# A change to a kernel

A Trainium2 kernel in raw Bass. Each change is traced through the code before it is run; then its result is given, and at the end why.

## The inputs

From the reference program:

~~~python
kernel_name = 'mk_cond_resid_d2_seqx_r2_80887e'
_drawn_inputs = setup_inputs
def setup_inputs(seed: int=0):
    np.random.seed(seed)
    _w = jnp.asarray
    def _rec_inputs():
        import jax
        import jax.numpy as jnp
        _rk = jax.random.key(seed)
        x = 0.5 + 0.2887 * jax.random.normal(jax.random.fold_in(_rk, 1), (2, 2048, 512), jnp.float32)
        _lenS = 2048 - jax.random.randint(jax.random.fold_in(_rk, 7), (2,), 0, max(1, 2048 // 4) + 1, jnp.int32)
        _lenS2 = 2048 - jax.random.randint(jax.random.fold_in(_rk, 8), (2,), 0, max(1, 2048 // 4) + 1, jnp.int32)
        condB_zX = jax.random.uniform(jax.random.fold_in(_rk, 11), (2,), jnp.float32, 0.0, 0.983423)
        condB_zY = jax.random.uniform(jax.random.fold_in(_rk, 12), (2,), jnp.float32, 0.0, 0.979075)
        condB_zR = jax.random.uniform(jax.random.fold_in(_rk, 13), (2,), jnp.float32, 0.0, 0.9968)
        itok_B_0_2 = jax.random.randint(jax.random.fold_in(_rk, 14), (2,), 0, 3, jnp.int32)
        return (x, condB_zX, condB_zY, condB_zR, itok_B_0_2)
    x, condB_zX, condB_zY, condB_zR, itok_B_0_2 = _rec_inputs()
    def _L0_cond_setup():
        import jax, jax.numpy as jnp
        import numpy as np
        key = jax.random.key(seed)
        k1, k2, k3, k4 = jax.random.split(key, 4)
        B, H, W = (64, 512, 512)
        return {'y': jax.random.uniform(k1, (B, H, W), dtype=jnp.float32), 'zX': jax.random.uniform(k2, (B, 1), dtype=jnp.float32), 'zY': jax.random.uniform(k3, (B, 1), dtype=jnp.float32), 'zR': jax.random.uniform(k4, (B, 1), dtype=jnp.float32), 'dx': 1, 'dy': 1}
    _L0_cond_all = _L0_cond_setup()
    _L0_cond_in = {k: v for k, v in _L0_cond_all.items() if k in ()}
    del _L0_cond_all
    def _L1_cond_setup():
        import jax, jax.numpy as jnp
        import numpy as np
        NEG_INF = -1e+30
        key = jax.random.key(seed)
        k1, k2, k3, k4, k5 = jax.random.split(key, 5)
        B, S, D, A = (16, 512, 512, 128)
        hidden = jax.random.normal(k1, (B, S, D), dtype=jnp.float32)
        W1 = jax.random.normal(k2, (D, A), dtype=jnp.float32) / np.sqrt(D)
        b1 = jax.random.normal(k3, (A,), dtype=jnp.float32) * 0.01
        v = jax.random.normal(k4, (A,), dtype=jnp.float32) / np.sqrt(A)
        prompt_type_ids = jax.random.randint(k5, (B,), 0, 3, dtype=jnp.int32)
        return {'hidden': hidden, 'W1': W1, 'b1': b1, 'v': v, 'prompt_type_ids': prompt_type_ids}
    _L1_cond_all = _L1_cond_setup()
    _L1_cond_in = {k: v for k, v in _L1_cond_all.items() if k in ('W1', 'b1', 'v')}
    del _L1_cond_all
    return {'x': x, 'condB_zX': condB_zX, 'condB_zY': condB_zY, 'condB_zR': condB_zR, 'itok_B_0_2': itok_B_0_2, 'L1_cond_W1': _L1_cond_in['W1'], 'L1_cond_b1': _L1_cond_in['b1'], 'L1_cond_v': _L1_cond_in['v']}
def setup_inputs(seed=0):
    import zlib
    import numpy as np
    out = dict(_drawn_inputs(seed))
    spreads = {}
    factors = {}
    for name, (base, spread) in spreads.items():
        noise = np.random.default_rng([zlib.crc32(name.encode()), seed]).standard_normal(out[name].shape)
        drawn = base * np.exp(spread * noise) if base else spread * noise
        out[name] = jnp.asarray(drawn.astype(out[name].dtype))
    for name, factor in factors.items():
        out[name] = (out[name] * factor).astype(out[name].dtype)
    return out
~~~

## The kernel

This version passes the check below. Parts that the changes do not touch are left out, as marked.

~~~python
from contextlib import ExitStack
import concourse.bass as bass
from concourse import mybir
NB = 2
S = 2048
D = 512
A = 128
P = 128
DC = D // P
R = P - 2
KG = 8
GB = 4
FULL = 2 * KG
REST = S - FULL * R
HALF = P // 2
PAIRS = NB * KG + 1
LAST = NB * FULL
TILES = LAST + 1
BIG = 1.0e30
V_MAX = 20.0
CLAMP = 80.0
XS = 4
OS = 6
SINGLE = 28
WHOLE = 5
TYPES = 3
HALVES = (slice(0, D // 2), slice(D // 2, D))
ORDER = (0, 2, 1, 3)
FIRST = 1
ASIDE = (3,) + tuple(range(5, 17))
def build(nc, x, zX, zY, zR, itok, W1, b1, v, out):
    f32, i32 = mybir.dt.float32, mybir.dt.int32
    ALU, ACT = mybir.AluOpType, mybir.ActivationFunctionType
    ctx = ExitStack()
    with ctx:
        def sb(name, shape, dt=f32):
            return ctx.enter_context(nc.sbuf_tensor(name, shape, dt))
        def pb(name, shape):
            return ctx.enter_context(nc.psum_tensor(name, shape, f32))
        def sem(name):
            return ctx.enter_context(nc.semaphore(name))
        X1 = sb("X1", [P, TILES, D])
        xin3 = sb("xin3", [P, XS * 2 * 3 * D])
        x3 = xin3[:, :].rearrange("p (s h q d) -> p s h q d", s=XS, h=2, q=3)
        xin = x3[:, :, :, 1, :]
        XT = sb("XT", [P, S])[:, :]
        lr = sb("lr", [P, 3, 2, D])
        sq = sb("sq", [P, 3, 2, D])
        x1T = sb("x1T", [P, 2, DC, GB * P])
        outs = sb("outs", [P, OS, D])
        hT = sb("hT", [A, GB * P])
        hTz = sb("hTz", [A, P])
        M4 = sb("M4", [P, 2, GB, P])
        Mz = sb("Mz", [P, P])
        ident = sb("ident", [P, P])
        offd = sb("offd", [P, P])
        tri = sb("tri", [P, 3, P])
        maskT = sb("maskT", [P, 2, P])
        triC = sb("triC", [P, P])
        onesC = sb("onesC", [P, 2, P])
        scl = sb("scl", [P, 2])
        nscl = sb("nscl", [P, 2])
        bia = sb("bia", [P, 2])
        W1s = sb("W1s", [P, DC, A])
        vb = sb("vb", [A, 2])
        vabs = sb("vabs", [A, 1])
        z = sb("z", [P, 3, 3])
        cdia = sb("cdia", [P, 3])
        off = sb("off", [P, 2])
        nzR = sb("nzR", [P, 3])
        one = sb("one", [P, 1])
        spare = sb("spare", [P, 1])
        cnti = sb("cnti", [P, FULL + 2], i32)
        cnt = sb("cnt", [P, FULL + 2])
        e = sb("e", [P, TILES])
        sc = sb("sc", [P, LAST])
        cs = sb("cs", [P, NB, FULL + 1])
        fac = sb("fac", [P, TILES])
        ti = sb("ti", [1, NB], i32)
        tfrow = sb("tfrow", [1, NB])
        tf = sb("tf", [P, NB])
        t = sb("t", [P, 3, NB])
        allow = sb("allow", [P, 3, NB])
        pen = sb("pen", [P, 3, NB])
        cslope = sb("cslope", [P, NB])
        cbase = sb("cbase", [P, NB])
        f = sb("f", [P, 2])
        fasti = sb("fasti", [P, 1], i32)
        srow = xin3[:, 4 * S:5 * S]
        w0 = xin3[:, 5 * S:6 * S]
# ... lines 91 to 96 left out
        ab = xin3[:, 0:4 * S].rearrange("p (q l) -> p q l", q=4)
        mF = sb("mF", [P, R + FULL * R])
        mB = sb("mB", [P, S + 1])
        nat = outs[:, 0:4, :].rearrange("p (h a) (k d) -> p h (a k) d", h=2, d=P)
        natm = outs[:, 4, 0:P]
        xps = pb("xps", [P, 2, D])
        tps = pb("tps", [P, 2, D])
        U = pb("U", [P, 2, D])
        hps = pb("hps", [P, D])
        sps = pb("sps", [P, D])
        LC, LN = 64, 128
        unit = hTz[0:1, :]
        zrows = XT[:, S // 2:S // 2 + 2 * P]
        zrow = zrows[0:1, 0:3 * NB].rearrange("o (q n) -> o q n", n=NB)
        rows = M4[0:1, 1, 0:2, :]
        zall, col = sps[:, 256:262], sps[:, 268:270]
        zwide = sps[:, 256:256 + 2 * P]
        total, tall = sps[:, 264:265], sps[:, 265:267]
        LT = 272
# ... lines 116 to 173 left out
        s_sc = sem("s_sc")
        s_M = sem("s_M")
        s_cs = sem("s_cs")
        s_tot = sem("s_tot")
        s_row = sem("s_row")
        s_L = sem("s_L")
        s_lc = sem("s_lc")
        s_Lz = sem("s_Lz")
        s_f = sem("s_f")
        s_c = sem("s_c")
        s_cz = sem("s_cz")
        s_cy = sem("s_cy")
        s_Uy = sem("s_Uy")
        s_U = sem("s_U")
        s_o = sem("s_o")
        s_store = [sem(f"s_store{k}") for k in range(OS // 2)]
        s_dve = sem("s_dve")
        s_dg = [sem(f"s_dg{n}") for n in range(NB)]
        s_arg = [sem(f"s_arg{n}") for n in range(NB)]
        s_exp = [sem(f"s_exp{n}") for n in range(NB)]
        s_nat = [sem(f"s_nat{n}") for n in range(NB)]
        s_gst = [sem(f"s_gst{n}") for n in range(NB)]
        block = ctx.enter_context(nc.Block())
        def tiles_of(p):
            return (2 * p,) if p == PAIRS - 1 else (2 * p, 2 * p + 1)
        def kind(p):
            return 2 if p == PAIRS - 1 else p % 2
        def turned_as(i):
            return (i + FIRST) % 2 if i < 2 else i
        def group(k):
            return tuple(range(GB * k, GB * k + GB))
        def in_order(j):
            return LAST if j == LAST else GB * (j // GB) + ORDER[j % GB]
        def place(i):
            k, b = divmod(i, GB)
            return b // 2, R * (2 * k + b % 2)
        def bank(j):
            if j in (LAST - 4, LAST - 3):
                return xps[:, j % 2, :]
            return U[:, j % 2, :]
        def scored(k):
            return sps[:, 0:GB] if k == 0 else hps[:, 0:GB]
        def carried(j):
            i = in_order(j)
            n, r = place(i)
            if r == R * (FULL - 1):
                return HALF * n, LAST
            return 0, i + 1 if i % 2 == 0 else i + GB - 1
        def aside(p):
            return sum(q <= p for q in ASIDE)
        def inside(p):
            return p + 1 - aside(p)
        def home(p):
            return U if p in (1, 3, 5) else xps
        def gone(p):
            return {1: 0, 2: 1, 3: 2, 4: 3, 5: 4, 6: 5}.get(p, p)
        def loads_of(p, h):
            if p == PAIRS - 1:
                return 8 if h == 0 else 0
            if p >= NB:
                return 1 if h == 0 else 0
            return 1
        def loaded(p, h):
            return 16 * sum(loads_of(q, h) for q in range(p % XS, p + 1, XS))
        def stored(q):
            return 16 * sum(1 for j in range(TILES) if j // 2 % 3 == q and (j >= SINGLE or j % 2 == 0)) + (16 if LAST // 2 % 3 == q else 0)
        @block.sync
        def _(sp):
            def load(p):
                to, done = xin[:, p % XS, :, :], s_x[p % XS]
                if p >= XS:
                    q = p - XS
                    sp.wait_ge(s_lr, q + 1)
                    sp.wait_ge(s_side, q + 2)
                    if q in ASIDE:
                        sp.wait_ge(s_ux, aside(q))
                        sp.wait_ge(s_ud, aside(q))
                    else:
                        sp.wait_ge(s_sq, inside(q))
                        sp.wait_ge(s_A, inside(q))
                if p == PAIRS - 1:
                    load_last()
                    return
                if p >= WHOLE:
                    n, r = place(2 * p)
                    rows_of_three = bass.AP(tensor=x.tensor, offset=(n * S + r - 2) * D, ap=[[D, P], [R * D, 2], [1, 3 * D]])
                    sp.dma_start(x3[:, p % XS, :, :, :].rearrange("p h q d -> p h (q d)"), rows_of_three).then_inc(done[0], 16)
                    return
                if p >= NB:
                    n, r = place(2 * p)
                    rows_of_one = bass.AP(tensor=x.tensor, offset=(n * S + r - 1) * D, ap=[[D, P], [R * D, 2], [1, D]])
                    sp.dma_start(to, rows_of_one).then_inc(done[0], 16)
                    return
                for h in (FIRST, 1 - FIRST):
                    if p == 0 and h != FIRST:
                        load_coefficients()
                    n, r = place(2 * p + h)
                    up = 2 if r == 0 else 0
                    sp.dma_start(to[up:P, h, :], x[n, r - 1 + up:r - 1 + P, :]).then_inc(done[h], 16)
            def load_coefficients():
                sp.wait_ge(s_zset, 1)
                sp.dma_start(zrow[:, 1, :], zY.rearrange("(o n) -> o n", o=1)).then_inc(s_small, 16)
                sp.dma_start(zrow[:, 2, :], zR.rearrange("(o n) -> o n", o=1)).then_inc(s_small, 16)
            def load_last():
                done = s_x[(PAIRS - 1) % XS][0]
                to = x3[:, (PAIRS - 1) % XS, 0, :, :]
                for n in range(NB):
                    at = HALF * n
                    for q in range(3):
                        up = REST + 1 if q < 2 else REST
                        sp.dma_start(to[at:at + up, q, :], x[n, S - REST - 2 + q:S - REST - 2 + q + up, :]).then_inc(done, 16)
                    sp.dma_start(to[at + REST:at + REST + 1, 2, :], x[n, S - 2:S - 1, :]).then_inc(done, 16)
            def load_near():
                p = 3
                n, r = place(2 * p)
                for q in (0, 2):
                    rows_of_two = bass.AP(tensor=x.tensor, offset=(n * S + r - 2 + q) * D, ap=[[D, P], [R * D, 2], [1, D]])
                    sp.dma_start(x3[:, p, :, q, :], rows_of_two).then_inc(s_near, 16)
            def store(j):
                n, r = place(in_order(j))
                sp.wait_ge(s_o, j + 2)
                both = out[:, r:r + R, :].rearrange("n r d -> r n d")
                sp.dma_start(both, outs[1:R + 1, j % OS:j % OS + 2, :]).then_inc(s_store[j // 2 % 3], 16)
            def store_single(j):
                src, done = outs[:, j % OS, :], s_store[j // 2 % 3]
                sp.wait_ge(s_o, TILES + 1 if j == LAST else j + 1)
                if j == LAST:
                    sp.dma_start(out[0, S - REST:S, :], src[1:REST + 1, :]).then_inc(done, 16)
                else:
                    n, r = place(in_order(j))
                    sp.dma_start(out[n, r:r + R, :], src[1:R + 1, :]).then_inc(done, 16)
            load(0)
            load(1)
            load(2)
            load(3)
            sp.dma_start(W1s[:, :, :], W1.rearrange("(c p) a -> p c a", p=P)).then_inc(s_w, 16)
            load_near()
            for p in range(4, 2 * XS - 1):
                load(p)
            for k in range(KG):
                j = GB * (k - 1)
                for h in range(2):
# ... lines 316 to 318 left out
                    if k >= 1:
                        store(j + 2 * h)
            for j in range(SINGLE, TILES):
                store_single(j)
            for q in range(OS // 2):
                sp.wait_ge(s_store[q], stored(q))
            sp.wait_ge(s_touch, 32)
        def x_there(eng, p, h):
            if loads_of(p, h) > 0:
                eng.wait_ge(s_x[p % XS][h], loaded(p, h))
            if p < NB and h == 0:
                eng.wait_ge(s_edge, 32)
        @block.scalar
        def _(act):
# ... lines 333 to 342 left out
            def sides(p, hs):
                act_to, act_from = lr[:, p % 3, hs, 0:D:D - 1], xin[:, p % XS, hs, 1:D - 1:D - 3]
                nc.scalar.activation(act_to, act_from, ACT.Copy, scale=2.0).then_inc(s_side, 1)
            def squared_first():
                act.wait_ge(s_off, 1)
                nc.scalar.activation(cdia[:, 0:2], off[:, :], ACT.Identity, bias=one[:, 0:1]).then_inc(s_dia, 1)
                for h, s_done in ((FIRST, s_sq0), (1 - FIRST, s_sq)):
                    x_there(act, 0, h)
                    nc.scalar.activation(sq[:, 0, h, :], xin[:, 0, h, :], ACT.Square).then_inc(s_done, 1)
                    sides(0, slice(h, h + 1))
            def squared(p):
                w = len(tiles_of(p))
                for h in range(w):
                    x_there(act, p, h)
                if p >= 3:
                    act.wait_ge(s_ev, p - 2)
                nc.scalar.activation(sq[:, p % 3, 0:w, :], xin[:, p % XS, 0:w, :], ACT.Square).then_inc(s_sq, 1)
                sides(p, slice(0, w))
            def factor_of_x(p):
                n, w = kind(p), len(tiles_of(p))
                for h in range(w):
                    x_there(act, p, h)
                act.wait_ge(s_ev, gone(p))
                if n == 2:
                    act.wait_ge(s_cz2, 4)
                else:
                    act.wait_ge(s_tri, 2)
                nc.scalar.activation(home(p)[:, 0:w, :], xin[:, p % XS, 0:w, :], ACT.Identity,
                                     bias=cdia[:, n:n + 1], scale=nzR[:, n:n + 1]).then_inc(s_u, 1)
                sides(p, slice(0, w))
            def keep_x1T(i):
                k = i // GB
                b = i - GB * k
                act.wait_ge(s_T, turned_as(i) + 1)
                if k >= 2:
                    act.wait_ge(s_h, k)
                nc.scalar.activation(x1T[:, k % 2, :, b * P:(b + 1) * P],
                                     tps[:, i % 2, :].rearrange("p (c t) -> p c t", c=DC), ACT.Copy).then_inc(s_xT, 1)
            def tanh(k):
                act.wait_ge(s_h, k + 2)
                if k >= 1:
                    act.wait_ge(s_s, k)
                if k == 0:
                    act.wait_ge(s_vb, 1)
                nc.scalar.activation(hT[:, :], hps[:, :], ACT.Tanh, bias=vb[:, 1:2]).then_inc(s_hT, 1)
            def tanh_last():
                act.wait_ge(s_hz, 1)
                nc.scalar.activation(hTz[:, :], xps[:, 0, 0:P], ACT.Tanh, bias=vb[:, 1:2]).then_inc(s_hzT, 1)
            def exp(k):
                i = GB * k
                act.wait_ge(s_s, k + 1)
                if k == 0:
                    act.wait_ge(s_bia, 2)
                nc.scalar.activation(e[:, i:i + GB], scored(k), ACT.Exp,
                                     bias=bia[:, 0:1], scale=scl[:, 0:1]).then_inc(s_e, 1)
            def keep_scores(k):
                i = GB * k
                act.wait_ge(s_s, k + 1)
                nc.scalar.activation(sc[:, i:i + GB], scored(k), ACT.Copy).then_inc(s_sc, 1)
            def exp_last():
                act.wait_ge(s_s, KG + 1)
                nc.scalar.activation(e[:, LAST:TILES], sps[:, LAST:TILES], ACT.Exp,
                                     bias=bia[:, 1:2], scale=scl[:, 1:2]).then_inc(s_e, 1)
            def weights(k, which=range(GB)):
                act.wait_ge(s_e, k + 1)
                if k >= 2:
                    act.wait_ge(s_U, GB * (k - 1))
                if k == 0:
                    act.wait_ge(s_msk, 2)
                for m in which:
                    i = in_order(GB * k + m)
                    nc.scalar.activation(M4[:, k % 2, i - GB * k, :], maskT[:, 0, :], ACT.Copy, scale=e[:, i:i + 1]).then_inc(s_M, 1)
            def weights_last():
                act.wait_ge(s_e, KG + 1)
                nc.scalar.activation(Mz[:, :], maskT[:, 1, :], ACT.Copy, scale=e[:, LAST:TILES]).then_inc(s_M, 1)
            def total_as_row(k):
                i = GB * k
                act.wait_ge(s_tot, k + 1)
                act.wait_ge(s_M, GB * k + GB)
                nc.scalar.activation(e[0:1, i:i + GB], sps[0:1, LT + i:LT + i + GB], ACT.Copy).then_inc(s_row, 1)
            def counted(k):
                act.wait_ge(s_L, k + 1)
                for h in range(2):
                    i = GB * k + h
                    nc.scalar.activation(sps[:, LN + i:LN + i + 3:2], sps[:, LC + i:LC + i + 3:2], ACT.Copy,
                                         scale=cnt[:, 2 * k + h:2 * k + h + 1]).then_inc(s_lc, 1)
            def carry(j):
                at, to = carried(j)
                act.wait_ge(s_U, j + 1)
                act.wait_ge(s_T, to + 1)
                nc.scalar.activation(X1[at:at + 1, to, :], bank(j)[0:1, :], ACT.Copy).then_inc(s_cz, 1)
            def carry_last():
                at, to = carried(LAST - 1)
                act.wait_ge(s_U, LAST)
                act.wait_ge(s_T, to + 1)
                for cols in HALVES:
                    nc.scalar.activation(X1[at:at + 1, to, cols], bank(LAST - 1)[0:1, cols], ACT.Copy).then_inc(s_cy, 1)
            def columns():
                act.wait_ge(s_col, 1)
                nc.scalar.activation(vb[:, :], col, ACT.Copy).then_inc(s_vb, 1)
                nc.scalar.activation(vabs[:, :], col[:, 0:1], ACT.Abs).then_inc(s_vabs, 1)
                act.wait_ge(s_ti, 16)
                nc.scalar.activation(tfrow[:, :], ti[:, :], ACT.Copy).then_inc(s_tf, 1)
            def masks():
                act.wait_ge(s_sel, 1)
                other = maskT[0:HALF, 1, HALF:P]
                nc.scalar.activation(other, other, ACT.Copy, scale=0.0).then_inc(s_mk, 1)
                act.wait_ge(s_mk, 1)
                nc.scalar.activation(triC[:, :], maskT[:, 1, :], ACT.Copy).then_inc(s_mk, 1)
                act.wait_ge(s_mk, 2)
                for to in (triC[0:1, 1:P], triC[HALF:HALF + 1, HALF + 1:P]):
                    nc.scalar.activation(to, to, ACT.Copy, scale=0.0).then_inc(s_mk, 1)
                nc.scalar.activation(maskT[:, 0, 0:1], scl[:, 0:1], ACT.Copy).then_inc(s_mk, 1)
                act.wait_ge(s_mk, 5)
                nc.scalar.activation(maskT[0:1, 0, 0:1], one[0:1, 0:1], ACT.Copy).then_inc(s_msk, 1)
            def first_carries():
                for n in range(NB):
                    i = 2 * n
                    act.wait_ge(s_T, turned_as(i) + 1)
                    nc.scalar.activation(X1[0:1, i, :], one[0:1, 0:1].to_broadcast([1, D]), ACT.Copy, scale=0.0).then_inc(s_c, 1)
            def halves():
                act.wait_ge(s_tri, 2)
                each = zall.rearrange("p (q n) -> p q n", n=NB)
                for n in range(NB):
                    half = slice(HALF * n, HALF * (n + 1))
                    nc.scalar.activation(z[half, :, 2:3], each[half, :, n:n + 1], ACT.Copy).then_inc(s_zlast, 1)
            def halves_taken():
                act.wait_ge(s_zlast, 2)
                to = cdia[:, 2:3]
                nc.scalar.activation(nzR[:, 2:3], z[:, 2, 2:3], ACT.Copy, scale=-1.0).then_inc(s_cz2, 1)
                nc.scalar.activation(to, z[:, 0, 2:3], ACT.Identity, bias=one[:, 0:1], scale=-2.0).then_inc(s_cz2, 1)
                act.wait_ge(s_cz2, 2)
                nc.scalar.activation(spare[:, :], z[:, 1, 2:3], ACT.Identity, bias=to, scale=-2.0).then_inc(s_cz2, 1)
                act.wait_ge(s_cz2, 3)
                nc.scalar.activation(to, z[:, 2, 2:3], ACT.Identity, bias=spare[:, 0:1], scale=1.0).then_inc(s_cz2, 1)
            def biases():
                act.wait_ge(s_v1, 1)
                act.wait_ge(s_nscl, 1)
                for q in range(2):
                    nc.scalar.activation(bia[:, q:q + 1], total, ACT.Copy, scale=nscl[:, q:q + 1]).then_inc(s_bia, 1)
            squared_first()
            act.dma_start(ti[:, :], itok.rearrange("(o n) -> o n", o=1)).then_inc(s_ti, 16)
# ... lines 485 to 499 left out
            act.wait_ge(s_scl, 1)
            nc.scalar.activation(nscl[:, :], scl[:, :], ACT.Copy, scale=-1.0).then_inc(s_nscl, 1)
            for i in (4, 5):
                keep_x1T(i)
# ... lines 504 to 507 left out
                keep_x1T(i)
            exp(0)
            keep_scores(0)
            weights(0)
            factor_of_x(6)
            first_carries()
            for k in range(1, KG):
                j = GB * (k - 1)
                tanh(k)
                total_as_row(k - 1)
                if k + 1 < KG:
                    for i in group(k + 1)[0:2]:
                        keep_x1T(i)
                else:
                    keep_x1T(LAST)
                counted(k - 1)
                carry(j)
                if k == KG - 1:
                    tanh_last()
                carry(j + 1)
                if 2 <= k < KG - 1:
                    factor_of_x(2 * k + 4)
                exp(k)
                if k + 1 < KG:
                    keep_scores(k)
                    for i in group(k + 1)[2:4]:
                        keep_x1T(i)
                    carry(j + 2)
                    carry(j + 3)
                    if k == 4:
                        halves_taken()
                    if k > 1:
                        weights(k)
                    if 2 * k + 5 < PAIRS:
                        factor_of_x(2 * k + 5)
                    if k == 1:
                        weights(k)
                else:
                    exp_last()
                    weights(k, (0, 1))
                    carry(j + 2)
                    weights(k, (2,))
                    carry(j + 3)
                    weights(k, (3,))
                    total_as_row(k)
            weights_last()
            keep_scores(KG - 1)
            for j in range(GB * (KG - 1), LAST - 1):
                carry(j)
            carry_last()
            act.wait_ge(s_o, TILES + 1)
            act.dma_start(out[1, S - REST:S, :], outs[HALF + 1:HALF + REST + 1, LAST % OS, :]).then_inc(s_store[LAST // 2 % 3], 16)
            act.wait_ge(s_fast, 1)
            short = act.value_load(fasti[0:1, 0:1])
            with act.If(short == 0):
                for n in range(NB):
                    act.wait_ge(s_arg[n], 1)
                    nc.scalar.activation(ab[:, :, :], ab[:, :, :], ACT.Exp).then_inc(s_exp[n], 1)
                    for q, w in enumerate((w0, w1, w2)):
                        act.wait_ge(s_arg[n], 2)
                        nc.scalar.activation(w, w, ACT.Exp).then_inc(s_exp[n], 1)
                    for q in range(OS // 2):
                        act.wait_ge(s_store[q], stored(q))
                    for c in range(DC):
                        act.wait_ge(s_nat[n], c + 1)
                        cols = slice(c * P, (c + 1) * P)
                        where = out[n, 0:FULL * R, :].rearrange("(k h q) d -> q h k d", h=2, q=R)
                        for h in range(2):
                            act.dma_start(where[:, h, :, cols], nat[1:R + 1, h, :, :]).then_inc(s_gst[n], 16)
# ... lines 577 to 582 left out
        def _(pool):
            seq = [0]
            def link(ins):
                seq[0] += 1
                ins.then_inc(s_pool, 1)
                pool.wait_ge(s_pool, seq[0])
            def left_right_first():
                src, to = xin[:, 0, :, :], lr[:, 0, :, :]
                for h, s_done in ((FIRST, s_lr0), (1 - FIRST, s_lr)):
                    x_there(pool, 0, h)
                    pool.tensor_tensor(to[:, h, 1:D - 1], src[:, h, 0:D - 2], src[:, h, 2:D], ALU.add).then_inc(s_done, 1)
            def left_right(p):
                w = len(tiles_of(p))
                src, to = xin[:, p % XS, 0:w, :], lr[:, p % 3, 0:w, :]
                for h in range(w):
                    x_there(pool, p, h)
                if p >= 3:
                    pool.wait_ge(s_ev, p - 2)
                pool.tensor_tensor(to[:, :, 1:D - 1], src[:, :, 0:D - 2], src[:, :, 2:D], ALU.add).then_inc(s_lr, 1)
            def left_right_second():
                src, to = xin[:, 1, :, :], lr[:, 1, :, :]
                for h in (FIRST, 1 - FIRST):
                    x_there(pool, 1, h)
                    last = pool.tensor_tensor(to[:, h, 1:D - 1], src[:, h, 0:D - 2], src[:, h, 2:D], ALU.add)
                last.then_inc(s_lr, 1)
            def above_below(p):
                w = len(tiles_of(p))
                if p < WHOLE:
                    pool.wait_ge(s_near, 32)
                else:
                    x_there(pool, p, 0)
                pool.wait_ge(s_ev, p - 2)
                pool.tensor_tensor(sq[:, p % 3, 0:w, :], x3[:, p % XS, 0:w, 0, :], x3[:, p % XS, 0:w, 2, :], ALU.add).then_inc(s_ud, 1)
            def local(p):
                left_right(p)
                if p in ASIDE:
                    above_below(p)
# ... lines 620 to 622 left out
            pool.wait_ge(s_set, 1)
            link(pool.affine_select(out=ident[:, :], in_=ident[:, :], compare_op=ALU.not_equal, fill=1.0, base=0,
                                    pattern=[[-1, P]], channel_multiplier=1))
            pool.wait_ge(s_set, 2)
# ... lines 627 to 633 left out
            link(pool.memset(scl[0:1, 0:1], 0.0))
            link(pool.iota(cnti[:, 0:FULL], pattern=[[R, FULL]], base=0, channel_multiplier=1))
            link(pool.iota(cnti[:, FULL:FULL + 2], pattern=[[-HALF, 2]], base=FULL * R, channel_multiplier=1))
            pool.nop().then_inc(s_pat, 1)
            def selected():
                pool.wait_ge(s_set, 3)
                for q in range(2):
                    link(pool.affine_select(out=maskT[:, q, :], in_=maskT[:, q, :], compare_op=ALU.is_ge, fill=0.0, base=0,
                                            pattern=[[1, P]], channel_multiplier=-1))
                pool.nop().then_inc(s_sel, 1)
            def sums(k):
                for h in range(2):
                    pool.wait_ge(s_e, k + 1)
                    pool.wait_ge(s_cs, 2 * k + h + 1)
                    q = 2 * k + h
                    pool.tensor_tensor(cs[:, :, q + 1], cs[:, :, q], e[:, GB * k + h:GB * k + h + 3:2], ALU.add).then_inc(s_cs, 1)
            left_right_first()
            selected()
            left_right_second()
            for p in range(2, 5):
                local(p)
            local(5)
            left_right(6)
            sums(0)
            above_below(6)
            for k in range(1, KG):
                if 2 * k + 5 < PAIRS:
                    local(2 * k + 5)
                sums(k)
                if 2 * k + 6 < PAIRS:
                    local(2 * k + 6)
        @block.vector
        def _(dve):
            vec = nc.vector
            def chain(s):
                seq = [0]
                def link(ins):
                    seq[0] += 1
                    ins.then_inc(s, 1)
                    dve.wait_ge(s, seq[0])
                return link
            link = chain(s_dve)
            glink = [chain(s) for s in s_dg]
            def settings():
                vec.memset(zrows, 0.0).then_inc(s_zset, 1)
                vec.memset(ident[:, :], 0.0).then_inc(s_set, 1)
                vec.memset(offd[:, :], 0.0).then_inc(s_set, 1)
                vec.memset(maskT[:, :, :], 1.0).then_inc(s_set, 1)
                link(vec.memset(scl[:, 1:2], 0.0))
                for n in range(NB):
                    link(vec.memset(scl[HALF * n:HALF * n + REST, 1:2], 1.0))
                    link(vec.memset(scl[HALF * n:HALF * n + 1, 1:2], 0.0))
                    link(vec.memset(scl[HALF * n + REST:HALF * n + REST + 1, 1:2], 1.0))
                link(vec.memset(onesC[:, :, :], 0.0))
                vec.memset(cs[:, :, 0:1], 0.0).then_inc(s_cs, 1)
            def counts():
                dve.wait_ge(s_pat, 1)
                vec.nop().then_inc(s_scl, 1)
                for q, (a, b) in enumerate(((1, HALF), (HALF + 1, P))):
                    link(vec.tensor_copy(onesC[:, q, a:b], scl[:, 0:1].to_broadcast([P, b - a])))
                link(vec.tensor_copy(cnt[:, :], cnti[:, :]))
                link(vec.tensor_copy(cnt[HALF:P, FULL:FULL + 1], cnt[HALF:P, FULL + 1:FULL + 2]))
                vec.memset(cnt[0:1, :], 1.0).then_inc(s_msk, 1)
            def constants():
                dve.wait_ge(s_zall, 1)
                vec.tensor_copy(z[:, :, 0:2], zall.rearrange("p (q n) -> p q n", n=NB)).then_inc(s_z, 1)
                dve.wait_ge(s_z, 1)
                link(vec.scalar_tensor_tensor(out=off[:, :], in0=zall[:, 0:2], scalar=-2.0, in1=z[:, 2, 0:2], op0=ALU.mult, op1=ALU.add))
                vec.scalar_tensor_tensor(out=off[:, :], in0=zall[:, 2:4], scalar=-2.0, in1=off[:, :],
                                         op0=ALU.mult, op1=ALU.add).then_inc(s_off, 1)
                dve.wait_ge(s_off, 1)
                dve.wait_ge(s_con, 1)
            def tridiagonal(n):
                by = U[:, 0, n * P:(n + 1) * P]
                if n == 0:
                    link(vec.scalar_tensor_tensor(out=by, in0=ident[:, :], scalar=off[:, n:n + 1], in1=ident[:, :],
                                                  op0=ALU.mult, op1=ALU.add))
                else:
                    dve.wait_ge(s_dia, 1)
                    link(vec.tensor_scalar(by, ident[:, :], cdia[:, n:n + 1], None, ALU.mult))
                vec.scalar_tensor_tensor(out=tri[:, n, :], in0=offd[:, :], scalar=z[:, 1, n:n + 1], in1=by,
                                         op0=ALU.mult, op1=ALU.add).then_inc(s_tri, 1)
            def evict_first():
                for h, s_in, s_two, s_sum, s_part, s_done in ((FIRST, s_A0, s_sq0, s_lr0, s_sqd0, s_ev0),
                                                              (1 - FIRST, s_A, s_sq, s_lr, s_sqd, s_ev)):
                    dve.wait_ge(s_in, 1)
                    dve.wait_ge(s_two, 1)
                    vec.scalar_tensor_tensor(out=xps[:, h, :], in0=sq[:, 0, h, :], scalar=nzR[:, 0:1], in1=xps[:, h, :],
                                             op0=ALU.mult, op1=ALU.add).then_inc(s_part, 1)
                    dve.wait_ge(s_part, 1)
                    dve.wait_ge(s_sum, 1)
                    dve.wait_ge(s_side, turned_as(h) + 1)
                    vec.scalar_tensor_tensor(out=X1[:, h, :], in0=lr[:, 0, h, :], scalar=z[:, 0, 0:1], in1=xps[:, h, :],
                                             op0=ALU.mult, op1=ALU.add).then_inc(s_done, 1)
            def evict_begin(p):
                w, n, to = len(tiles_of(p)), kind(p), home(p)[:, 0:len(tiles_of(p)), :]
                dve.wait_ge(s_u, aside(p))
                if n == 2:
                    dve.wait_ge(s_cz2, 4)
                vec.tensor_tensor(to, to, xin[:, p % XS, 0:w, :], ALU.mult).then_inc(s_ux, 1)
                m = aside(p)
                dve.wait_ge(s_ux, m)
                dve.wait_ge(s_ud, m)
                vec.scalar_tensor_tensor(out=to, in0=sq[:, p % 3, 0:w, :], scalar=z[:, 1, n:n + 1], in1=to,
                                         op0=ALU.mult, op1=ALU.add).then_inc(s_vert, 1)
# ... lines 739 to 756 left out
            def decision():
                dve.wait_ge(s_v1, 1)
                dve.wait_ge(s_ty, 1)
                vec.tensor_copy(tf[:, :], tall).then_inc(s_tok, 1)
                link(vec.tensor_scalar(f[:, 0:1], tall[:, 0:1], 0.0, None, ALU.is_equal))
                link(vec.tensor_scalar(f[:, 1:2], tall[:, 1:2], 0.0, f[:, 0:1], ALU.is_equal, ALU.mult))
                vec.tensor_scalar(fasti[:, :], total, V_MAX, f[:, 1:2], ALU.is_le, ALU.mult).then_inc(s_fast, 1)
# ... lines 764 to 776 left out
            def factors(k):
                i = GB * k
                if k == KG - 1:
                    dve.wait_ge(s_L, KG)
                    count = cnt[:, 2 * k:2 * k + 2].rearrange("p (o h) -> p o h", o=1).to_broadcast([P, NB, 2])
                    vec.tensor_tensor(sps[:, LN + i:LN + i + GB].rearrange("p (n h) -> p n h", n=NB),
                                      sps[:, LC + i:LC + i + GB].rearrange("p (n h) -> p n h", n=NB), count, ALU.mult).then_inc(s_lc, 2)
                dve.wait_ge(s_lc, 2 * k + 2)
                vec.reciprocal(fac[:, i:i + GB], sps[:, LN + i:LN + i + GB]).then_inc(s_f, 1)
            def factors_last():
                dve.wait_ge(s_Lz, 1)
                vec.tensor_tensor(sps[:, LN + LAST:LN + TILES], sps[:, LC + LAST:LC + TILES], cnt[:, FULL:FULL + 1], ALU.mult).then_inc(s_lc, 1)
                dve.wait_ge(s_lc, 2 * KG + 1)
                vec.reciprocal(fac[:, LAST:TILES], sps[:, LN + LAST:LN + TILES]).then_inc(s_f, 1)
            def output(j):
                i = in_order(j)
                dve.wait_ge(s_U, j + 1)
                dve.wait_ge(s_f, j // GB + 1)
                if j >= OS:
                    dve.wait_ge(s_store[j // 2 % 3], 16 * (j // OS))
                if j < LAST - 1:
                    dve.wait_ge(s_cz, j + 1)
                else:
                    dve.wait_ge(s_cy, 2)
                vec.scalar_tensor_tensor(out=outs[:, j % OS, :], in0=bank(j), scalar=fac[:, i:i + 1], in1=X1[:, i, :],
                                         op0=ALU.mult, op1=ALU.add).then_inc(s_o, 1)
            def output_last():
                to = outs[:, LAST % OS, :]
                dve.wait_ge(s_f, KG + 1)
                dve.wait_ge(s_store[LAST // 2 % 3], 16 * (LAST // OS))
                for h, cols in enumerate(HALVES):
                    dve.wait_ge(s_Uy, h + 1)
                    vec.scalar_tensor_tensor(out=to[:, cols], in0=tps[:, h, 0:D // 2], scalar=fac[:, LAST:TILES], in1=X1[:, LAST, cols],
                                             op0=ALU.mult, op1=ALU.add).then_inc(s_o, 1)
            def middle(j):
                output(j)
                output(j + 1)
            def ending():
                factors(KG - 2)
                middle(GB * (KG - 2))
                middle(GB * (KG - 2) + 2)
                factors(KG - 1)
                for j in range(GB * (KG - 1), LAST):
                    output(j)
                factors_last()
                output_last()
            settings()
            constants()
            tridiagonal(0)
            link(vec.tensor_scalar(nzR[:, 0:2], zall[:, 4:6], -1.0, None, ALU.mult))
            counts()
            tridiagonal(1)
# ... lines 829 to 844 left out
            def general(n):
# ... lines 846 to 864 left out
                def score_columns(h):
                    lk(vec.tensor_copy(wide, col[:, :, 2 * n + h:2 * n + h + 1].to_broadcast([P, KG, P])))
                    return wide
# ... lines 868 to 905 left out
                for q in range(OS // 2):
                    dve.wait_ge(s_store[q], stored(q))
                tiles = X1[:, 0:LAST, :].rearrange("p (k b) d -> p k b d", b=GB)
                for c in range(DC):
# ... lines 910 to 951 left out
        def _(pe):
            mm = nc.tensor.matmul
            def stencil_first():
                pe.wait_ge(s_tri, 1)
                for h, s_done in ((FIRST, s_A0), (1 - FIRST, s_A)):
                    x_there(pe, 0, h)
                    mm(xps[:, h, :], tri[:, 0, :], xin[:, 0, h, :], start=True, stop=True).then_inc(s_done, 1)
            def stencil(p):
                n = kind(p)
                pe.wait_ge(s_tri, max(n + 1, 2))
                if gone(p) >= 1:
                    pe.wait_ge(s_ev, gone(p))
                for h in (range(len(tiles_of(p))) if p != 1 else (FIRST, 1 - FIRST)):
                    x_there(pe, p, h)
                    last = mm(home(p)[:, h, :], tri[:, n, :], xin[:, p % XS, h, :], start=True, stop=True)
                last.then_inc(s_A, 1)
            def turn(i):
                if i == FIRST:
                    pe.wait_ge(s_ev0, 1)
                else:
                    pe.wait_ge(s_ev, i // 2 + 1)
                if i >= 2:
                    pe.wait_ge(s_xT, turned_as(i - 2) + 1)
                for c in range(DC):
                    last = nc.tensor.transpose(tps[:, i % 2, c * P:(c + 1) * P], X1[:, i, c * P:(c + 1) * P], ident[:, :])
                last.then_inc(s_T, 1)
            def w1_product(k, part=slice(0, GB * P)):
                pe.wait_ge(s_xT, GB * k + part.stop // P)
                if k >= 2:
                    pe.wait_ge(s_sc, k)
                elif k == 1:
                    pe.wait_ge(s_hT, 1)
                else:
                    pe.wait_ge(s_w, 16)
                for c in range(DC):
                    last = mm(hps[:, part], W1s[:, c, :], x1T[:, k % 2, c, part], start=(c == 0), stop=(c == DC - 1))
                last.then_inc(s_h, 1)
            def w1_last():
                pe.wait_ge(s_xT, TILES)
                pe.wait_ge(s_ev, PAIRS)
                for c in range(DC):
                    last = mm(xps[:, 0, 0:P], W1s[:, c, :], x1T[:, KG % 2, c, 0:P], start=(c == 0), stop=(c == DC - 1))
                last.then_inc(s_hz, 1)
            def scores(k):
                pe.wait_ge(s_hT, k + 1)
                for b in range(GB):
                    last = mm(scored(k)[:, b:b + 1], hT[:, b * P:(b + 1) * P], vb[:, 0:1], start=True, stop=True)
                last.then_inc(s_s, 1)
            def scores_last():
                pe.wait_ge(s_hzT, 1)
                pe.wait_ge(s_f, KG - 1)
                pe.wait_ge(s_fast, 1)
                mm(sps[:, LAST:TILES], hTz[:, :], vb[:, 0:1], start=True, stop=True).then_inc(s_s, 1)
            def totals(k):
                i = GB * k
# ... lines 1007 to 1009 left out
                if k >= 1:
                    pe.wait_ge(s_f, k)
                else:
                    pe.wait_ge(s_msk, 2)
                    pe.wait_ge(s_sc, 1)
                if k == KG - 2:
                    pe.wait_ge(s_fast, 1)
                mm(sps[0:1, LT + i:LT + i + GB], scl[:, 0:1], cs[:, :, 2 * k:2 * k + 2], start=True, stop=True).then_inc(s_tot, 1)
            def lengths(k):
                i = GB * k
                to = sps[:, LC + i:LC + i + GB]
                pe.wait_ge(s_row, k + 1)
                if k == TYPES:
                    pe.wait_ge(s_tf, 1)
                    mm(tall, unit, tfrow[:, :], start=True, stop=True).then_inc(s_ty, 1)
                mm(to, maskT[:, 0, :], e[:, i:i + GB], start=True, stop=True).then_inc(s_L, 1)
            def lengths_last():
                to = sps[:, LC + LAST:LC + TILES]
                pe.wait_ge(s_cs, 2 * KG + 1)
                pe.wait_ge(s_f, KG)
                mm(to, triC[:, :], e[:, LAST:TILES], start=True, stop=False)
                mm(to, onesC[:, 0, :], cs[:, 0, FULL:FULL + 1], start=False, stop=False)
                mm(to, onesC[:, 1, :], cs[:, 1, FULL:FULL + 1], start=False, stop=True).then_inc(s_Lz, 1)
            def pooled(j):
                i, k = in_order(j), j // GB
                pe.wait_ge(s_M, j + 1)
                if j >= 2:
                    pe.wait_ge(s_cz, j - 1)
                else:
                    pe.wait_ge(s_c, j + 1)
                    pe.wait_ge(s_ev, 6)
                if j >= LAST - 2:
                    pe.wait_ge(s_o, j - 3)
                elif j >= LAST - 4:
                    pe.wait_ge(s_hzT, 1)
                elif j >= 2:
                    pe.wait_ge(s_o, j - 1)
                mm(bank(j), M4[:, k % 2, i - GB * k, :], X1[:, i, :], start=True, stop=True).then_inc(s_U, 1)
            def pooled_last():
                pe.wait_ge(s_M, TILES)
                pe.wait_ge(s_cz, LAST - 1)
                for h, cols in enumerate(HALVES):
                    pe.wait_ge(s_cy, h + 1)
                    mm(tps[:, h, 0:D // 2], Mz[:, :], X1[:, LAST, cols], start=True, stop=True).then_inc(s_Uy, 1)
            def warm(*widths):
                for w in widths:
                    mm(hps[:, 0:w], one[:, 0:1].to_broadcast([P, P]), one[:, 0:1].to_broadcast([P, w]), start=True, stop=True)
            pe.wait_ge(s_one, 1)
            warm(512)
            pe.wait_ge(s_one, 2)
            pe.wait_ge(s_small, 48)
            mm(zwide, hTz[:, :], zrows, start=True, stop=True).then_inc(s_zall, 1)
# ... lines 1062 to 1112 left out
_INS = ["x", "condB_zX", "condB_zY", "condB_zR", "itok_B_0_2", "L1_cond_W1", "L1_cond_b1", "L1_cond_v"]
def kernel(**inputs):
# ... lines 1115 to 1119 left out
    for name in _INS:
        a = np.ascontiguousarray(inputs[name])
        arrays[f"in_{name}"] = a
        args.append(nc.dram_tensor(f"in_{name}", a.shape, mybir.dt.from_np(a.dtype), kind="ExternalInput").ap())
    out = nc.dram_tensor("out", (NB, S, D), mybir.dt.float32, kind="ExternalOutput").ap()
# ... lines 1125 to 1128 left out
~~~

## The check

Each version is built for the chip and then run in the instruction-level simulator with its race detector on. The run must end, and the outputs must be finite and agree with the reference within bounds. A version can fail by a data race, a semaphore race, a deadlock, NaN or inf, wrong values, a read of memory that it has not written, or a refusal by the build. The simulator fills memory that was never written with NaN and refuses most reads of bytes that still belong to an earlier tile.

## Change 1, to the kernel above

~~~diff
--- before.py
+++ after.py
@@ -72,6 +72,9 @@
         spare = sb("spare", [P, 1])
         cnti = sb("cnti", [P, FULL + 2], i32)
         cnt = sb("cnt", [P, FULL + 2])
+        cnt0 = sb("cnt0", [P, FULL])
+        length = sb("length", [P, 1])
+        diag = sb("diag", [P, P])
         e = sb("e", [P, TILES])
         sc = sb("sc", [P, LAST])
         cs = sb("cs", [P, NB, FULL + 1])
@@ -186,6 +189,9 @@
         s_Uy = sem("s_Uy")
         s_U = sem("s_U")
         s_o = sem("s_o")
+        s_len = sem("s_len")
+        s_diag = sem("s_diag")
+        s_oa = sem("s_oa")
         s_store = [sem(f"s_store{k}") for k in range(OS // 2)]
         s_dve = sem("s_dve")
         s_dg = [sem(f"s_dg{n}") for n in range(NB)]
@@ -213,6 +219,12 @@
             return U[:, j % 2, :]
         def scored(k):
             return sps[:, 0:GB] if k == 0 else hps[:, 0:GB]
+        def scaled(j):
+            return j % GB == GB - 1 and 1 <= j // GB < KG - 2
+        def by_scalar(j):
+            return sum(scaled(q) for q in range(j + 1))
+        def by_vector(j):
+            return j + 1 - by_scalar(j)
         def carried(j):
             i = in_order(j)
             n, r = place(i)
@@ -291,12 +303,14 @@
                     sp.dma_start(x3[:, p, :, q, :], rows_of_two).then_inc(s_near, 16)
             def store(j):
                 n, r = place(in_order(j))
-                sp.wait_ge(s_o, j + 2)
+                sp.wait_ge(s_o, by_vector(j + 1))
+                if by_scalar(j + 1) > 0:
+                    sp.wait_ge(s_oa, by_scalar(j + 1))
                 both = out[:, r:r + R, :].rearrange("n r d -> r n d")
                 sp.dma_start(both, outs[1:R + 1, j % OS:j % OS + 2, :]).then_inc(s_store[j // 2 % 3], 16)
             def store_single(j):
                 src, done = outs[:, j % OS, :], s_store[j // 2 % 3]
-                sp.wait_ge(s_o, TILES + 1 if j == LAST else j + 1)
+                sp.wait_ge(s_o, by_vector(LAST) + 1 if j == LAST else by_vector(j))
                 if j == LAST:
                     sp.dma_start(out[0, S - REST:S, :], src[1:REST + 1, :]).then_inc(done, 16)
                 else:
@@ -426,6 +440,19 @@
                     i = GB * k + h
                     nc.scalar.activation(sps[:, LN + i:LN + i + 3:2], sps[:, LC + i:LC + i + 3:2], ACT.Copy,
                                          scale=cnt[:, 2 * k + h:2 * k + h + 1]).then_inc(s_lc, 1)
+            def last_length(k):
+                i = GB * k + GB - 1
+                if k >= 2:
+                    act.wait_ge(s_diag, k - 1)
+                nc.scalar.activation(length[:, :], sps[:, LC + i:LC + i + 1], ACT.Copy,
+                                     scale=cnt0[:, 2 * k + 1:2 * k + 2]).then_inc(s_len, 1)
+            def output_scaled(j):
+                i = in_order(j)
+                act.wait_ge(s_U, j + 1)
+                act.wait_ge(s_f, j // GB + 1)
+                if j >= OS:
+                    act.wait_ge(s_store[j // 2 % 3], 16 * (j // OS))
+                nc.scalar.activation(outs[:, j % OS, :], bank(j), ACT.Copy, scale=fac[:, i:i + 1]).then_inc(s_oa, 1)
             def carry(j):
                 at, to = carried(j)
                 act.wait_ge(s_U, j + 1)
@@ -521,6 +548,8 @@
                 else:
                     keep_x1T(LAST)
                 counted(k - 1)
+                if scaled(j + 3):
+                    last_length(k - 1)
                 carry(j)
                 if k == KG - 1:
                     tanh_last()
@@ -534,6 +563,8 @@
                         keep_x1T(i)
                     carry(j + 2)
                     carry(j + 3)
+                    if scaled(j + 3):
+                        output_scaled(j + 3)
                     if k == 4:
                         halves_taken()
                     if k > 1:
@@ -555,7 +586,7 @@
             for j in range(GB * (KG - 1), LAST - 1):
                 carry(j)
             carry_last()
-            act.wait_ge(s_o, TILES + 1)
+            act.wait_ge(s_o, by_vector(LAST) + 1)
             act.dma_start(out[1, S - REST:S, :], outs[HALF + 1:HALF + REST + 1, LAST % OS, :]).then_inc(s_store[LAST // 2 % 3], 16)
             act.wait_ge(s_fast, 1)
             short = act.value_load(fasti[0:1, 0:1])
@@ -647,6 +678,12 @@
                     pool.wait_ge(s_cs, 2 * k + h + 1)
                     q = 2 * k + h
                     pool.tensor_tensor(cs[:, :, q + 1], cs[:, :, q], e[:, GB * k + h:GB * k + h + 3:2], ALU.add).then_inc(s_cs, 1)
+            def lengths_in(k):
+                to = M4[:, k % 2, GB - 1, :]
+                pool.wait_ge(s_M, GB * k + GB)
+                pool.wait_ge(s_len, k)
+                link(pool.tensor_scalar(diag[:, :], ident[:, :], length[:, 0:1], None, ALU.mult))
+                pool.tensor_tensor(to, to, diag[:, :], ALU.add).then_inc(s_diag, 1)
             left_right_first()
             selected()
             left_right_second()
@@ -659,6 +696,8 @@
             for k in range(1, KG):
                 if 2 * k + 5 < PAIRS:
                     local(2 * k + 5)
+                if scaled(GB * k - 1):
+                    lengths_in(k - 1)
                 sums(k)
                 if 2 * k + 6 < PAIRS:
                     local(2 * k + 6)
@@ -693,6 +732,8 @@
                     link(vec.tensor_copy(onesC[:, q, a:b], scl[:, 0:1].to_broadcast([P, b - a])))
                 link(vec.tensor_copy(cnt[:, :], cnti[:, :]))
                 link(vec.tensor_copy(cnt[HALF:P, FULL:FULL + 1], cnt[HALF:P, FULL + 1:FULL + 2]))
+                link(vec.tensor_copy(cnt0[:, :], cnt[:, 0:FULL]))
+                link(vec.memset(cnt0[0:1, :], 0.0))
                 vec.memset(cnt[0:1, :], 1.0).then_inc(s_msk, 1)
             def constants():
                 dve.wait_ge(s_zall, 1)
@@ -810,7 +851,8 @@
                                              op0=ALU.mult, op1=ALU.add).then_inc(s_o, 1)
             def middle(j):
                 output(j)
-                output(j + 1)
+                if not scaled(j + 1):
+                    output(j + 1)
             def ending():
                 factors(KG - 2)
                 middle(GB * (KG - 2))
@@ -1038,12 +1080,16 @@
                 else:
                     pe.wait_ge(s_c, j + 1)
                     pe.wait_ge(s_ev, 6)
+                if scaled(j):
+                    pe.wait_ge(s_diag, by_scalar(j))
                 if j >= LAST - 2:
-                    pe.wait_ge(s_o, j - 3)
+                    pe.wait_ge(s_o, by_vector(j - 4))
                 elif j >= LAST - 4:
                     pe.wait_ge(s_hzT, 1)
+                elif j >= 2 and scaled(j - 2):
+                    pe.wait_ge(s_oa, by_scalar(j - 2))
                 elif j >= 2:
-                    pe.wait_ge(s_o, j - 1)
+                    pe.wait_ge(s_o, by_vector(j - 2))
                 mm(bank(j), M4[:, k % 2, i - GB * k, :], X1[:, i, :], start=True, stop=True).then_inc(s_U, 1)
             def pooled_last():
                 pe.wait_ge(s_M, TILES)
~~~

### Trace

1. Hunks in order.
 - New SBUF `cnt0` [P,16], `length` [P,1], `diag` [P,P].
 - New semaphores `s_len`, `s_diag`, `s_oa`.
 - Helpers `scaled`, `by_scalar`, `by_vector`.
 - `store` splits its wait over `s_o` and `s_oa`; `store_single` has its `s_o` wait renumbered.
 - New ACT `last_length` (reads the `sps` bank, writes `length`) and `output_scaled` (reads a `U` bank, writes `outs`), called in the k loop. The final `s_o` wait on ACT is renumbered.
 - New Pool `lengths_in`: writes `diag`, adds into `M4[:, k%2, 3]`, and is called before `sums(k)`.
 - DVE fills `cnt0` and skips `output(j + 1)` for scaled tiles.
 - PE `pooled` waits on `s_diag`, `s_oa` or the renumbered `s_o`.

2. Space. Here FULL=16, REST=32, TILES=33. Printed SBUF allocations, bytes per partition: X1 67584, xin3 49152, XT 8192, lr and sq 24576, x1T 16384, outs 12288, hT 2048, hTz 512, M4 4096, Mz, ident and offd 1536, tri 1536, maskT 1024, triC 512, onesC 1024, W1s 2048, mF 8568, mB 8196. These give 209276. The small tensors add 908, making 210184. The change adds 64+4+512=580, giving 210764. The usable size of about 208 KiB is 212992. Padding every small tensor to 32 bytes gives about 211424. The printed total fits; lines 91 to 96 are left out.

3. Arithmetic. `scaled` holds for j = 7, 11, 15, 19, 23. Each has `ORDER[3]` = 3, so i=j and the weights lie in `M4[:, k%2, 3, :]`. `length` is LC times `cnt0`, with count column 2k+1, the column `counted` uses for h=1. Adding diag(length) gives U plus length·X1, and `fac` = 1/length on rows 1 to 127 returns U·fac + X1. Row 0 must stay the raw carry: `vec.memset(cnt0[0:1, :], 0.0)` makes its term zero, and rows 1 to R are stored. The values agree within fp32 rounding.

4. Does `cnt0` exist before use? The copy from `cnt` is linked, the row-0 memset is linked, and then `cnt`'s own memset raises `s_msk`. ACT passes `act.wait_ge(s_msk, 2)` in `weights(0)`, before the first `last_length(1)` at k=2. Closed.

5. `lengths_in`, kk=1 to 5. `last_length(1)` brings `s_len` to 1 and Pool waits `s_len` 1; kk=5 waits 5. Pool waits `s_M` GB·kk+4, so `weights(kk)` is done. `diag` is linked before it is read, and both operations work in SBUF, the first with a [P,1] scalar. Overwriting `length` waits `s_diag` k-1: `last_length(2)` waits 1, `last_length(5)` waits 4. The next write of `diag` follows through `s_len`. PE waits `s_diag` by_scalar(7)=1 up to by_scalar(23)=5, and a later `weights` reuse of the slot waits `s_U`. Closed.

6. Output counts. by_vector(7)=7, so `store(6)` waits `s_o` 7 and `s_oa` 1. by_vector(LAST)=33-5=28, and the last output makes two increments, hence 29. `pooled(9)` waits `s_oa` 1 because it reuses U bank 1 of tile 7; `pooled(25)` waits 5. `pooled(30)` waits by_vector(26)=22, which is `output(26)`. `output_scaled(7)` waits `s_store[0]` >= 16 before reusing slot 1. Counts close.

7. Can `output_scaled` deadlock? At k it waits `s_f` k, from `factors(k-1)`. That needs `s_lc` 2k, raised by `counted(k-1)` earlier on ACT. The DVE main loop is left out, but `carry(j+2)` already needs `pooled(j+2)`, which needs `output(j)`, which itself waits `s_f` k; so `factors(k-1)` does not hang on anything ACT issues later. Pool's `local(2k+5)` needs `s_ev` 2k+3, and ACT's `keep_x1T(4k+7)` or earlier turns already imply it. No cycle is found.

8. Who else uses the `sps` bank while `last_length` reads it? `sps` is [P,512] fp32, one 2 KiB bank, holding LC, LN, LT and the scalars. ACT runs `counted(k-1)`, whose second activation ends with `s_lc` = 2k, then at once `last_length(k-1)`, reading `sps[:, LC + i:LC + i + 1]`. At k=2 its only wait is the earlier `s_L`; from k=3 there is also an `s_diag` wait for the previous group.

9. On DVE, `factors(k-1)` waits `dve.wait_ge(s_lc, 2 * k + 2)` in its own numbering, so 4 for group 1. It then runs `vec.reciprocal(fac[:, i:i + GB], sps[:, LN + i:LN + i + GB])`. The value 4 is reached by the second activation of `counted(1)`, before `last_length(1)`. `last_length` raises only `s_len`, which DVE does not wait for in any printed line, and ACT waits `s_f` only later, in `output_scaled`. So ACT and DVE may read the same bank on all partitions together. Nothing printed orders them, for groups 1 to 5.

10. Are two reads harmless? The Trainium skill's PSUM page says two different engines on one bank and quadrant collide, reads against reads included and disjoint columns included, with wrong data and an error. The existing code orders such reads too: `output` waits `s_cz` j+1 although it needs no byte of `carry(j)`, and `halves` waits `s_tri` 2, after DVE's reads of `zall`. Before the change, ACT's reads in `counted` were finished when `s_lc` released the reciprocal.

11. Could a PE write meet `last_length` as well? `totals(k)` writes LT in the same bank after `s_f` k. It needs the `cs` column from `sums(k)`, which Pool issues after `lengths_in(k-1)` has waited for `s_len`. The `s_cs` wait itself is probably in the left-out lines 1007 to 1009, so this pairing rests on them. `decision` also reads `sps`, but its place on DVE is not printed.

12. `output_scaled` against DVE in `U`: tile 7 uses bank 1, its carry is earlier on ACT, and DVE skips that tile. The next writer of the bank waits `s_oa`. Closed.

13. Weighing. Counts, values, space and progress hold as far as printed. The remaining fault is the unordered ACT and DVE reads of the `sps` bank, first met in group 1, between `last_length(1)` and the reciprocal of `factors(1)`. No printed wait closes it, and the two are released by the same moment. Whether the detector counts two reads as a conflict is the residual doubt. The forecast is a PSUM bank conflict.

Verdict before the run: it fails with a data race (chance of passing: 36 in 100).

### Result

The version failed with a data race.

~~~text
PsumBankConflict: PSUM bank conflict (core 0): DVE READ(sps) and the earlier Activation READ(sps) both use PSUM bank 7, partitions 0-31, and nothing orders them: the earlier instruction is Activation instruction #85 and engine DVE is only synchronized with Activation instructions through #84.
Prior Instruction I-359 : ACT Activation out=[dt.float32@length_set:[[1, 128], [1, 1]]] in=[dt.float32@sps_set+71:[[512, 128], [1, 1]], 0, dt.float32@cnt0_set+3:[[16, 128], [1, 1]], 0] func=ActivationFunctionType.Copy  update:S[s_len]++1
Current Instruction I-1115 : DVE Reciprocal wait:S[s_lc]>=4 out=[dt.float32@fac_set+4:[[33, 128], [1, 4]]] in=[dt.float32@sps_set+132:[[512, 128], [1, 4]]]  update:S[s_f]++1
~~~

## Trying a fix

Steps 8, 9 and 13 found it: Activation #85 is `last_length(1)`, and the DVE reciprocal of `factors(1)` waits only `s_lc` 4, reached at #84. A repair can finish the `length` read before `counted` releases DVE, so here that read moves ahead with its own `s_L` wait.

~~~diff
--- before.py
+++ after.py
@@ -443,4 +443,5 @@
             def last_length(k):
                 i = GB * k + GB - 1
+                act.wait_ge(s_L, k + 1)
                 if k >= 2:
                     act.wait_ge(s_diag, k - 1)
@@ -548,7 +549,7 @@
                 else:
                     keep_x1T(LAST)
-                counted(k - 1)
                 if scaled(j + 3):
                     last_length(k - 1)
+                counted(k - 1)
                 carry(j)
                 if k == KG - 1:
~~~

Every `s_lc` increment that DVE needs now follows `last_length` on Activation, for all five groups; `totals`, which waits for `s_f`, is also behind it. The `s_L` wait covers the PE write. `counted` now sits behind `s_diag`, but `total_as_row` likely already needs `sums`, which Pool issues after that `lengths_in`, so no cycle is seen. Left-out DVE lines could hide a second fault; that risk looks small. Chance of passing: 85 in 100.

The patched version passed the check.

The run confirms that reading `length` ahead of `counted` removes the conflict; the patched version was not run on a chip. The patch cures the fault and keeps the scaled outputs. For groups 2 to 5 `counted` now also sits behind the previous group's `s_diag`; that `total_as_row` already implied this was a guess at left-out lines. The two hunks were run only together. A wait on `s_len` in `factors` for the five groups could also have ordered the two reads; it was not run.

## Why change 1 failed

Accesses of two engines to one PSUM bank and quadrant conflict when nothing orders them, reads included, even at disjoint columns. The rule comes from the Trainium skill's PSUM page, which measured ScalarE reads against VectorE reads raising the error and mostly returning wrong data when they overlap, so the values could be wrong on a chip too (not run). In the passing kernel ACT's last read of those columns was in `counted` itself, so `s_lc` covered it.

The trace in hindsight. The forecast was right. Step 9 decided it, and step 10 supplied the rule that reads collide with reads. The message settles step 13's doubt whether the check counts two reads. Step 2 (lines 91 to 96), step 7 (DVE main loop) and step 11 (the `s_cs` wait and the place of `decision`) rested partly on left-out lines. The patched version's pass shows that the check reported no further fault there.

To carry over. When a change adds an access to a PSUM bank that another engine also uses in the same quadrant, check that a chain of waits orders the two accesses, in either direction, even if the columns differ and neither side writes. A semaphore raised before the new access does not cover it.
